# A change to a kernel

A Trainium2 kernel in raw Bass. Each change is traced through the code before it is run; then its result is given, and at the end why.

## The inputs

From the reference program:

~~~python
kernel_name = 'mk_adaln_d2_jaxref_r8_0394e6'
~~~

The reference program's inputs, by name, type and shape:

~~~text
L0_attn_inputs_q: float32 [8, 512, 128]
L0_attn_wq: float32 [128, 128]
L0_attn_bq: float32 [128]
L0_attn_aq: float32 [1]
L0_attn_wk: float32 [128, 128]
L0_attn_bk: float32 [128]
L0_attn_ak: float32 [1]
L0_attn_wv: float32 [128, 128]
L0_attn_bv: float32 [128]
L0_attn_av: float32 [1]
L0_attn_wo: float32 [128, 128]
L0_attn_bo: float32 [128]
L0_ffn_gate_w: float32 [8, 128]
L0_ffn_gate_b: float32 [8]
L0_ffn_rms_w: float32 [8]
L0_ffn_w1: float32 [8, 128, 256]
L0_ffn_b1: float32 [8, 256]
L0_ffn_w2: float32 [8, 256, 128]
L0_ffn_b2: float32 [8, 128]
L0_c: float32 [8, 128]
L0_wmod: float32 [128, 768]
L1_attn_W_q: float32 [128, 128]
L1_attn_W_k: float32 [128, 128]
L1_attn_W_v: float32 [128, 128]
L1_attn_W_o: float32 [128, 128]
L1_attn_W_down_kv: float32 [128, 32]
L1_attn_W_up_k: float32 [32, 128]
L1_attn_W_up_v: float32 [32, 128]
L1_ffn_W1: float32 [512, 128]
L1_ffn_b1: float32 [512]
L1_ffn_W2: float32 [128, 512]
L1_ffn_b2: float32 [128]
L1_ffn_scale: float32 []
L1_c: float32 [8, 128]
L1_wmod: float32 [128, 768]
~~~

## The kernel

This version passes the check below. Parts that the changes do not touch are left out, as marked.

~~~python
import math
from itertools import zip_longest
from contextlib import ExitStack
import numpy as np
import concourse.bass as bass
from concourse import mybir
F32 = mybir.dt.float32
BF16 = mybir.dt.bfloat16
U32 = mybir.dt.uint32
ALU = mybir.AluOpType
ACT = mybir.ActivationFunctionType
AX_X = mybir.AxisListType.X
B, S, D = 8, 512, 128
H, DH = 16, 8
P = 128
NT = S // P
GH = 4
NG = H // GH
GROUPS = B * NG
HEADS = B * H
SPLITS = 3
KROWS = SPLITS * SPLITS * DH
VC = DH + 1
EX, HID = 8, 256
EU = EX * HID // P
MH = 512
MU = MH // P
LN_EPS = 1e-5
ATT_EPS = 1e-5
RMS_EPS = float(np.finfo(np.float32).eps)
NORM_EPS = 1e-6
YAT_BASE = math.sqrt(D) / math.log(1 + D)
DOT_SCALE = 1 / math.sqrt(D)
ZERO_GUARD = 1e-12
SA, CA, GA, SB, CB, GB = range(6)
LAYER = {"B": 0, "D": 1}
LAG = {"B": 3, "D": 2}
UNROLL = 8
OUT_LAG = 7
FILL = 2
PAIR = 2
TURNS = B // PAIR
class Order:
    def __init__(self, eng, sem, base):
        self.eng, self.sem, self.base, self.n = eng, sem, base, 0
    def __call__(self, ins):
        self.n += 1
        ins.then_inc(self.sem, 1)
        self.eng.wait_ge(self.sem, self.base + self.n)
OWN = {"dveA": 32, "dveC": 35, "dveE": 15, "actA": 2, "actC": 3, "actE": 1}
def own_base(eng, ph, i):
    before = sum(OWN[eng + q] * TURNS for q in "ACE"[:"ACE".index(ph)])
    return i * OWN[eng + ph] + before
SCORES0 = 2 * GH * 2 - 7
TURNED0 = 13
BEFORE = {"C": 0, "E": B // PAIR * EU}
XC0 = 1
QUOT0 = 3
PV0 = 2
DOWN0 = 4
STACK = 2 * SPLITS * SPLITS * 16
class At:
    def __init__(self, turn, L):
        self.place = turn * 2
        self.turn = turn + LAYER[L] * (HEADS // UNROLL)
        self.group, self.head = self.turn * 2, self.turn * UNROLL
def build(nc, xT, cT, wmod, wqkv, bqkv, alpha, wo0, bo0, gwT, gb, rms, w1, b1, w2, b2,
# ... lines 68 to 70 left out
    with ctx:
        def sb(name, shape, dt=F32):
            return ctx.enter_context(nc.sbuf_tensor(name, shape, dt))
        sems = {}
        def sem(name):
            if name not in sems:
                sems[name] = ctx.enter_context(nc.semaphore(name))
            return sems[name]
# ... lines 79 to 88 left out
        ident = sb("ident", [P, P])
# ... lines 90 to 95 left out
        w_qkv = sb("w_qkv", [P, 3, D])
        b_qkv = sb("b_qkv", [P, 3])
        al = sb("al", [P, 3])
        s_base = sb("s_base", [P, 3])
        s_yat = sb("s_yat", [P, 3])
        wn = sb("wn", [P, 3])
        wo0_sb = sb("wo0_sb", [P, D])
        bo0_sb = sb("bo0_sb", [P, 1])
        gw_sb = sb("gw_sb", [P, EX])
        gb_sb = sb("gb_sb", [P, EX])
        rms_sb = sb("rms_sb", [P, EX])
        w1_sb = big[:, 46 * S:50 * S].rearrange("p (u c) -> p u c", u=EU)
        b1_sb = sb("b1_sb", [P, EU])
        w2_sb = big[:, 50 * S:54 * S].rearrange("p (u c) -> p u c", u=EU)
        b2_sb = sb("b2_sb", [P, EX])
        b2s = sb("b2s", [P, 1])
        l1w_sb = sb("l1w_sb", [P, 3, D])
# ... lines 113 to 120 left out
        ps = ctx.enter_context(nc.psum_tensor("ps", [P, 8, 512], F32))
        HS = NT * S
        Y = [big[:, n * HS:(n + 1) * HS] for n in range(4)]
        A = [big[:, (4 + n) * HS:(5 + n) * HS] for n in range(2)]
        PT = [big[:, (6 + 4 * n) * HS:(10 + 4 * n) * HS].rearrange("p (j t s) -> p j t s", j=GH, t=NT)
              for n in range(2)]
        class Work:
            def __init__(self, p):
                self.p = p
                self.mb = mbs[:, p, :]
                self.ev = evs[:, p]
                self.tiny = tinies[:, p, :]
                def at(*slots):
                    for n in slots:
                        yield big[:, (23 * p + n) * S:(23 * p + n + 1) * S]
                self.xb, self.xc, self.sq, self.t, self.h = at(0, 1, 2, 5, 6)
                self.rest, self.y = at(14, 14)
                self.vs, self.rs, self.ts = (self.tiny[:, 32 + 4 * n:36 + 4 * n] for n in range(3))
                self.nv, self.c, self.cs = (self.tiny[:, 44 + NT * H * n:44 + NT * H * (n + 1)] for n in range(3))
                self.q, self.k, self.vv, self.den, self.qq, self.kk, self.cx = at(7, 8, 9, 13, 15, 16, 17)
                self.d = list(at(10, 11, 12))
                self.os, self.oT, self.ao, self.kv, self.lat, self.ngb = at(10, 11, 12, 10, 11, 15)
                self.g = list(at(7, 8, 9, 13))
                self.w1e, self.w2e, self.evm, self.ev2, self.res = at(15, 16, 17, 18, 12)
                pair = lambda n: big[:, (23 * p + n) * S:(23 * p + n) * S + SPLITS * S // 2].bitcast(BF16)\
                    .rearrange("p (a s) -> p a s", a=SPLITS)
                self.pq, self.pk = pair(19), pair(21)
            def bank(self, n):
                return ps[:, 4 * self.p + n, :]
            def sem(self, ph, name):
                return sem(f"{ph}{self.p}_{name}")
        tinies = sb("tinies", [P, PAIR, 44 + 3 * NT * H])
        evs = sb("evs", [32, PAIR, 2, P])
# ... lines 154 to 158 left out
        def bank(n):
            return ps[:, n, :]
        block = ctx.enter_context(nc.Block())
        def wait_apart(eng, s, value):
            if not isinstance(value, int):
                value = eng.to_reg(value)
            eng.wait_ge(sem("loaded"), LOADED)
            eng.wait_ge(s, value)
        def in_turns(*steps):
            for _ in zip_longest(*steps):
                pass
        def norm_mean(w):
            nc.tensor.matmul(w.bank(0), mean_w[:, :], w.xb, start=True, stop=True)\
              .then_inc(w.sem("N", "mean"), 1)
        def norm_var(pe, w, n):
            pe.wait_ge(w.sem("N", "sq"), n + 1)
            for t in range(NT):
                last = nc.tensor.matmul(w.bank(1)[:, t:t + 1], w.sq[:, t * P:(t + 1) * P], mean_w[:, 0:1],
                                        start=True, stop=True)
            last.then_inc(w.sem("N", "var"), 1)
        def spread(src, dst):
            for t in range(NT):
                last = nc.tensor.matmul(dst[:, t * P:(t + 1) * P], src(t), ident[:, :], start=True, stop=True)
            return last
        def norm_spread(pe, w, n):
            pe.wait_ge(w.sem("N", "rs"), n + 1)
            spread(lambda t: w.rs[:, t:t + 1].broadcast_to([P, P]), w.bank(1))\
              .then_inc(w.sem("N", "rb"), 1)
        def norm_pe(pe, w, n):
            pe.wait_ge(w.sem("N", "x"), n + (1 - TURNS))
            norm_mean(w)
            yield
            norm_var(pe, w, n)
            yield
            norm_spread(pe, w, n)
            yield
        def norm_act(act, own, w, n):
            act.wait_ge(w.sem("N", "xc"), n + 1 + XC0)
            nc.scalar.activation(w.sq, w.xc, ACT.Square).then_inc(w.sem("N", "sq"), 1)
            yield
            act.wait_ge(w.sem("N", "v"), n + 1)
            own(nc.scalar.activation(w.rs, w.vs, ACT.Ln))
            nc.scalar.activation(w.rs, w.rs, ACT.Exp, scale=-0.5).then_inc(w.sem("N", "r"), 1)
            yield
        def newton(own, v, r, t, done, to=None):
            own(nc.vector.tensor_tensor(t, r, r, ALU.mult))
            own(nc.vector.tensor_tensor(t, t, v, ALU.mult))
            own(nc.vector.tensor_scalar(t, t, -0.5, 1.5, ALU.mult, ALU.add))
            if to is None:
                nc.vector.tensor_tensor(r, r, t, ALU.mult).then_inc(done, 1)
            else:
                wide = lambda a: a.unsqueeze(2).broadcast_to([P, NT * H, DH])
                nc.vector.tensor_tensor(to.rearrange("p (n d) -> p n d", d=DH), wide(r), wide(t), ALU.mult)\
                  .then_inc(done, 1)
        def norm_dve(dve, own, w, n, shift, gain):
            dve.wait_ge(w.sem("N", "mean"), n + 1)
            nc.vector.tensor_tensor(w.xc, w.xb, w.bank(0), ALU.subtract).then_inc(w.sem("N", "xc"), 1)
            yield
            dve.wait_ge(w.sem("N", "var"), n + 1)
            nc.vector.tensor_scalar(w.vs, w.bank(1)[:, 0:NT], LN_EPS, None, ALU.add).then_inc(w.sem("N", "v"), 1)
            yield
            dve.wait_ge(w.sem("N", "r"), n + 1)
            newton(own, w.vs, w.rs, w.ts, w.sem("N", "rs"))
            yield
            dve.wait_ge(w.sem("N", "rb"), n + 1)
            own(nc.vector.tensor_tensor(w.h, w.xc, w.bank(1), ALU.mult))
            nc.vector.tensor_scalar(w.h, w.h, w.mb[:, gain:gain + 1], w.mb[:, shift:shift + 1],
                                    ALU.mult, ALU.add).then_inc(w.sem("N", "h"), 1)
            yield
        def split(own, w, src, dst, done):
            own(nc.vector.tensor_copy(dst[:, 0, :], src))
            own(nc.vector.tensor_tensor(w.rest, src, dst[:, 0, :], ALU.subtract))
            own(nc.vector.tensor_copy(dst[:, 1, :], w.rest))
            own(nc.vector.tensor_tensor(w.rest, w.rest, dst[:, 1, :], ALU.subtract))
            nc.vector.tensor_copy(dst[:, 2, :], w.rest).then_inc(done, 1)
        def store_parts(act, ph, w, i):
            for o in range(2):
                wait_apart(act, w.sem(ph, ("pq", "pk")[o]), i + 1 + o)
                for a in range(SPLITS):
                    dst = parts["AC".index(ph), o, bass.ds(i * PAIR + w.p, 1), :, a, :, :]
                    act.dma_start(dst.rearrange("o h d t -> (o h) d t"), (w.pq, w.pk)[o][:, a, :])\
                       .then_inc(w.sem(ph, "stored"), 16)
        def parts_stored(eng, ph):
            for w in work:
                eng.wait_ge(w.sem(ph, "stored"), 16 + TURNS * 2 * SPLITS * 16)
        def load_x(sp, src, w, i, norms):
            wait_apart(sp, w.sem("N", "xc"), norms)
            sp.dma_start(w.xb, src[:, bass.ts(i * PAIR + w.p, S)]).then_inc(w.sem("N", "load"), 16)
        def values_to_groups(own, w, i, n):
            by = w.bank(n).rearrange("p (t g j d) -> p g t j d", t=NT, g=NG, j=GH)
            for g in range(NG):
                own(nc.vector.tensor_copy(vall[:, bass.ds(i * (PAIR * NG) + (w.p * NG + g), 1), :, :, 0:DH]
                                          .rearrange("p o t j d -> p (o t) j d"), by[:, g]))
        def batch_in_pool(pool, ph, w, i, done, with_out):
            wait_apart(pool, done, i + 1)
            nc.gpsimd.tensor_copy(w.mb, mod[:, bass.ds(i * PAIR + w.p, 1), :].rearrange("p o m -> p (o m)"))\
              .then_inc(w.sem("N", "mb"), 1)
            if with_out:
                for g in range(NG):
                    nc.gpsimd.tensor_copy(
                        w.os.rearrange("p (t g c) -> p t g c", t=NT, g=NG)[:, :, g, :],
                        oall[:, bass.ds(i * (PAIR * NG) + (w.p * NG + g), 1), :, :].rearrange("p o t c -> p (o t) c"))\
                      .then_inc(w.sem("O", "os"), 1)
        def attn_out_pe(pe, ph, w, i, n, wo):
            pe.wait_ge(w.sem("O", "os"), n * NG + NG)
            for t in range(NT):
                last = nc.tensor.transpose(w.bank(0)[:, t * P:(t + 1) * P], w.os[:, t * P:(t + 1) * P],
                                           ident[:, :])
            last.then_inc(w.sem("O", "oT"), 1)
            yield
            pe.wait_ge(w.sem("O", "oTs"), n + 1)
            nc.tensor.matmul(w.bank(1), wo[:, :], w.oT, start=True, stop=True)\
              .then_inc(w.sem("O", "ao"), 1)
            yield
        def attn_out_dve(dve, own, ph, w, i, n, bias, gate):
            dve.wait_ge(w.sem("O", "oT"), n + 1)
            nc.vector.tensor_copy(w.oT, w.bank(0)).then_inc(w.sem("O", "oTs"), 1)
            yield
            dve.wait_ge(w.sem("N", "mb"), i + (TURNS * "ACE".index(ph) + 1))
            dve.wait_ge(w.sem("N", "load"), i * 16 + (TURNS * "ACE".index(ph) + 1) * 16)
            dve.wait_ge(w.sem("O", "ao"), n + 1)
            own(nc.vector.tensor_scalar(w.ao, w.bank(1), bias, w.mb[:, gate:gate + 1], ALU.add, ALU.mult))
            nc.vector.tensor_tensor(w.xb, w.xb, w.ao, ALU.add).then_inc(w.sem("N", "x"), 1)
            yield
        def mlp_pe(pe, ph, w, i, n, up, down):
            def rise(u):
                if u >= 2:
                    pe.wait_ge(w.sem("O", "gelu"), i * n + (BEFORE[ph] + u - 1))
                nc.tensor.matmul(w.bank(u % 2), up(u), w.h, start=True, stop=True)\
                  .then_inc(w.sem("O", "up"), 1)
            rise(0)
            rise(1)
            yield
            for u in range(n):
                if u + 2 < n:
                    rise(u + 2)
                pe.wait_ge(w.sem("O", "gelu"), i * n + (BEFORE[ph] + u + 1))
                nc.tensor.matmul(w.bank(2), down(u), w.g[u % 4], start=(u == 0), stop=(u == n - 1))\
                  .then_inc(w.sem("O", "down"), 1)
                yield
        def mlp_act(act, ph, w, i, n, bias):
            for u in range(n):
                act.wait_ge(w.sem("O", "down"), i * n + (BEFORE[ph] + u + 1))
                act.wait_ge(w.sem("O", "up"), i * n + (BEFORE[ph] + u + 1))
                nc.scalar.activation(w.g[u % 4], w.bank(u % 2), ACT.Gelu, bias=bias[:, u:u + 1])\
                  .then_inc(w.sem("O", "gelu"), 1)
                yield
        def each_slot(eng, L, slot, late=0):
            for turn in range(FILL):
                for s in range(UNROLL):
                    slot(s, At(turn, L), lambda n, turn=turn: turn * UNROLL + n >= 0)
            with eng.Fori(FILL, HEADS // UNROLL) as i:
                at = At(i, L)
                for s in range(UNROLL):
                    slot(s, at, lambda n: True)
            end = At(HEADS // UNROLL, L)
            for s in range(LAG[L] + OUT_LAG + late):
                slot(s, end, lambda n: n < 0)
        def attn_sp(sp, L):
            src_of = [parts[LAYER[L], o].rearrange("b (g j) a d t -> (b g) j a d t", g=NG) for o in range(2)]
            with sp.Fori(0, GROUPS // 2) as i:
                for g in range(2):
                    sp.wait_ge(sem("scores"), At(i, L).head * 2 + (8 * g + 1))
                    for a in range(SPLITS):
                        for r in range(SPLITS):
                            row = (a * SPLITS + r) * DH
                            for o, st, part in ((0, qst, r), (1, kst, a)):
                                src = src_of[o][bass.ds(i * 2 + g, 1), :, part, :, :]
                                sp.dma_start(st[row:row + DH, g, :, :], src.rearrange("o j d t -> d (o j) t"))\
                                  .then_inc(sem(f"stack{g}"), 16)
        def attn_pool(pool, L):
            with pool.Fori(0, GROUPS // 2) as i:
                for g in range(2):
                    wait_apart(pool, sem("pv"), At(i, L).group + (g + 1))
                    nc.gpsimd.tensor_copy(
                        vg[:, g, :, :, 0:VC],
                        vall[:, bass.ds(i * 2 + g, 1), :, :, :].rearrange("p o t j c -> p (o t) j c"))\
                      .then_inc(sem("vg"), 1)
        def attn_pe(pe, L, wait_read):
            def scores(n, chunks, at):
                par = (n // GH) % 2
                if n % GH == 0 and chunks[0] == 0:
                    pe.wait_ge(sem(f"stack{par}"), at.turn * STACK + STACK)
                for c in chunks:
                    wait_read(n, c, at)
                    for t in (2 * c, 2 * c + 1):
                        last = nc.tensor.matmul(bank(t), qst[:, par, n % GH, t * P:(t + 1) * P],
                                                kst[:, par, n % GH, :], start=True, stop=True)
                    last.then_inc(sem("scores"), 1)
            def transposes(n, kts, at):
                if kts[0] == 0:
                    pe.wait_ge(sem("probs"), at.head + (n + 1))
                for kt in kts:
                    pe.wait_ge(sem(f"evac{kt % 2}"), at.head * 2 + (2 * n + kt // 2 + 1))
                    for t in range(NT):
                        last = nc.tensor.transpose(ps[:, 4 + kt % 2, t * P:(t + 1) * P],
                                                   Y[n % 4][:, t * S + kt * P:t * S + (kt + 1) * P], ident[:, :])
                    last.then_inc(sem("turned"), 1)
            def values(n, kt, at):
                g, par = n // GH, (n // GH) % 2
                if kt == 0:
                    for k in range(2):
                        pe.wait_ge(sem(f"evac{k}"), at.head * 2 + (8 * g + 9))
                    pe.wait_ge(sem("vg"), at.group + (g + 1))
                    pe.wait_ge(sem("pvs"), at.group + (g + 1))
                for j in range(GH):
                    last = nc.tensor.matmul(ps[32 * j:32 * j + 32, 6, :], vg[:, par, kt, j, :], PT[par][:, j, kt, :],
                                            start=(kt == 0), stop=(kt == NT - 1))
                if kt == NT - 1:
                    last.then_inc(sem("pv"), 1)
            def by_token(n, at):
                g, par = n // GH, (n // GH) % 2
                pe.wait_ge(sem("pvs"), at.group + (g + 2))
                pe.wait_ge(sem("out"), at.group + (g + 1))
                for t in range(NT):
                    last = nc.tensor.transpose(ps[:, 7, t * P:(t + 1) * P], pvs[:, par, t * P:(t + 1) * P],
                                               ident[:, :])
                last.then_inc(sem("pvT"), 1)
# ... lines 377 to 391 left out
        def group_out_dve(dve, L, n, at, on):
# ... lines 393 to 397 left out
            if n % GH == 2 and on(m):
                dve.wait_ge(sem("pvT"), at.group + (g + 1))
                by = bank(7).rearrange("p (m c) -> p m c", c=32)
                nc.vector.reciprocal(rec[:, par, :], by[:, :, DH]).then_inc(sem("rec"), 1)
                dve.wait_ge(sem("rec"), at.group + (g + 1))
                dst = oall[:, bass.ds(at.place + g, 1), :, :].rearrange("p o t (j d) -> p (o t j) d", d=DH)
# ... lines 404 to 406 left out
        def attn1_act(act):
            def slot(s, at, on):
                if on(s):
                    act.wait_ge(sem("turned"), at.head * 4 + (4 * s + 1))
                    for c in range(2):
                        act.wait_ge(sem("scores"), at.head * 2 + (2 * s + c + 1 + SCORES0))
                        nc.scalar.activation(Y[s % 4][:, c * 2 * S:(c + 1) * 2 * S],
                                             ps[:, 2 * c:2 * c + 2, :].rearrange("p a s -> p (a s)"),
                                             ACT.Square).then_inc(sem("scored"), 1)
                n = s - 1
                if on(n):
                    act.wait_ge(sem("abs"), at.head + (n + 1))
                    nc.scalar.activation(A[n % 2], A[n % 2], ACT.Ln).then_inc(sem("ln"), 1)
                    act.wait_ge(sem("ln"), at.head + (n + 1))
                    nc.scalar.activation(A[n % 2], A[n % 2], ACT.Exp, scale=-2.0).then_inc(sem("inv"), 1)
                n = s - 2
                if on(n):
                    act.wait_ge(sem("bias"), at.head + (n + 1))
                    for t in range(NT):
                        sl = Y[n % 4][:, t * S:(t + 1) * S]
# ... lines 427 to 429 left out
        def attn1_dve(dve):
            def evac(n, kt, at):
                dve.wait_ge(sem("turned"), at.head * 4 + (4 * n + kt + 1 + TURNED0))
                nc.vector.tensor_copy(PT[(n // GH) % 2][:, n % GH, kt, :], bank(4 + kt % 2))\
                  .then_inc(sem(f"evac{kt % 2}"), 1)
            def slot(s, at, on):
                if on(s):
                    dve.wait_ge(sem("scored"), at.head * 2 + (2 * s + 4))
                    nc.vector.tensor_scalar(Y[s % 4], Y[s % 4], 1.0, ZERO_GUARD, ALU.subtract, ALU.subtract)\
                      .then_inc(sem("den"), 1)
                    dve.wait_ge(sem("den"), at.head + (s + 1))
                    nc.vector.tensor_scalar(A[s % 2].bitcast(U32), Y[s % 4].bitcast(U32), 0x7fffffff, None,
                                            ALU.bitwise_and).then_inc(sem("abs"), 1)
# ... lines 443 to 457 left out
                if on(n):
                    dve.wait_ge(sem("quot"), at.head * 4 + (4 * n + 4 + QUOT0))
                    nc.vector.tensor_scalar(nb[:, n % 4, :], mx[:, n % 4, :], -0.5, None, ALU.mult)\
                      .then_inc(sem("bias"), 1)
            each_slot(dve, "B", slot)
        def attn2_act(act):
            def slot(s, at, on):
                for t in range(NT):
                    n = s - 1
                    if on(n):
                        if t == 0:
                            act.wait_ge(sem("bias"), at.head + (n + 1))
                        sl = Y[n % 4][:, t * S:(t + 1) * S]
                        ins = nc.scalar.activation(sl, sl, ACT.Exp, bias=nb[:, n % 4, t:t + 1], scale=DOT_SCALE)
# ... lines 472 to 479 left out
        def attn2_dve(dve):
            def slot(s, at, on):
# ... lines 482 to 494 left out
                if on(s):
                    dve.wait_ge(sem("quot"), at.head * 4 + (4 * s + 4 + QUOT0))
                    nc.vector.tensor_scalar(nb[:, s % 4, :], mx[:, s % 4, :], -DOT_SCALE, None, ALU.mult)\
                      .then_inc(sem("bias"), 1)
                group_out_dve(dve, "D", s - 2, at, on)
            each_slot(dve, "D", slot)
# ... lines 501 to 509 left out
        LOADED = 16 * len(loads)
        @block.sync
        def _(sp):
            for dst, src in loads:
                sp.dma_start(dst, src).then_inc(sem("loaded"), 16)
            sp.wait_ge(sem("modps"), 1)
            with sp.Fori(0, TURNS) as i:
# ... lines 517 to 521 left out
            sp.wait_ge(sem("out"), GROUPS + 1)
            sp.dma_start(w1_sb, w1).then_inc(sem("experts"), 16)
            sp.dma_start(w2_sb, w2).then_inc(sem("experts"), 16)
            with sp.Fori(0, TURNS) as i:
                for w in work:
                    wait_apart(sp, w.sem("C", "xst"), i * 16 + 16)
# ... lines 528 to 530 left out
                    sp.dma_start(x1[:, bass.ts(i * PAIR + w.p, S)], w.xb).then_inc(w.sem("C", "xst"), 16)
            parts_stored(sp, "C")
            for w in work:
                sp.wait_ge(w.sem("C", "xst"), 16 + 16 * TURNS)
# ... lines 535 to 546 left out
        def _(pool):
# ... lines 548 to 559 left out
            pool.wait_ge(sem("base"), 1)
            nc.gpsimd.tensor_tensor(s_yat[:, :], s_base[:, :], al[:, :], ALU.pow).then_inc(sem("yat"), 1)
            pool.wait_ge(sem("mod"), 1)
            with pool.Fori(0, TURNS) as i:
                for w in work:
                    batch_in_pool(pool, "A", w, i, w.sem("A", "pk"), False)
            for w in work:
                pool.wait_ge(w.sem("A", "pk"), TURNS + 1)
# ... lines 568 to 572 left out
                    batch_in_pool(pool, "C", w, i, w.sem("C", "pk"), True)
            for w in work:
                pool.wait_ge(w.sem("C", "pk"), TURNS + 1)
            attn_pool(pool, "D")
            pool.wait_ge(sem("out"), 2 * GROUPS + 1)
            with pool.Fori(0, TURNS) as i:
                for w in work:
                    batch_in_pool(pool, "E", w, i, w.sem("E", "res"), True)
        def first_guess(act, own, ready, v, r, done, i):
            act.wait_ge(ready, i + 1)
            own(nc.scalar.activation(r, v, ACT.Ln))
            nc.scalar.activation(r, r, ACT.Exp, scale=-0.5).then_inc(done, 1)
        def a_act(act, w, i):
            own = Order(act, w.sem("N", "act"), own_base("act", "A", i))
            yield from norm_act(act, own, w, i)
            act.wait_ge(w.sem("N", "h"), i + 1)
            nc.scalar.activation(w.sq, w.h, ACT.Square).then_inc(w.sem("A", "h2"), 1)
            act.wait_ge(w.sem("A", "dot"), i + 1)
            for j in range(3):
                nc.scalar.activation(w.d[j], w.bank(1 + j), ACT.Square).then_inc(w.sem("A", "d2"), 1)
            yield
            act.wait_ge(w.sem("A", "qkv"), i * 3 + 1)
            nc.scalar.activation(w.qq, w.q, ACT.Square).then_inc(w.sem("A", "qq"), 1)
            act.wait_ge(w.sem("A", "qkv"), i * 3 + 2)
            nc.scalar.activation(w.kk, w.k, ACT.Square).then_inc(w.sem("A", "qq"), 1)
            yield
            first_guess(act, own, w.sem("A", "nv"), w.nv, w.c, w.sem("A", "c"), i)
            yield
            store_parts(act, "A", w, i)
            assert own.n == OWN["actA"]
        def c_act(act, w, i):
            own = Order(act, w.sem("N", "act"), own_base("act", "C", i))
            yield from norm_act(act, own, w, i * 2 + TURNS)
            first_guess(act, own, w.sem("C", "ms"), w.tiny[:, 0:4], w.tiny[:, 4:8], w.sem("C", "rms"), i)
            yield
            act.wait_ge(w.sem("C", "lm"), i + 1)
            nc.scalar.activation(w.t[:, 32:64], w.t[:, 0:32], ACT.Exp, scale=2.0).then_inc(w.sem("C", "le"), 1)
            yield
            yield from mlp_act(act, "C", w, i, EU, b1_sb)
            if w.p == 0:
                nc.scalar.preload_act_table_set("natural_log_exp_and_others")
            yield from norm_act(act, own, w, i * 2 + (TURNS + 1))
            store_parts(act, "C", w, i)
            assert own.n == OWN["actC"]
        def e_act(act, w, i):
            own = Order(act, w.sem("N", "act"), own_base("act", "E", i))
            yield from norm_act(act, own, w, i + 3 * TURNS)
            yield from mlp_act(act, "E", w, i, MU, mb1_sb)
            assert own.n == OWN["actE"]
        @block.scalar
        def _(act):
            act.wait_ge(sem("loaded"), LOADED)
            nc.scalar.preload_act_table_set("natural_log_exp_and_others")
            nc.scalar.activation(sil[:, 0], c_sb[:, :, :], ACT.Exp, scale=-1.0).then_inc(sem("sil_e"), 1)
            with act.Fori(0, TURNS) as i:
                in_turns(*(a_act(act, w, i) for w in work))
# ... lines 629 to 637 left out
        def a_pe(pe, w, i):
# ... lines 639 to 648 left out
            last.then_inc(w.sem("A", "dot"), 1)
            pe.wait_ge(w.sem("A", "h2"), i + 1)
            nc.tensor.matmul(w.bank(0), ones[:, :], w.sq, start=True, stop=True).then_inc(w.sem("A", "n2"), 1)
            yield
            pe.wait_ge(w.sem("A", "s2"), i + 1)
            for t in range(NT):
                last = nc.tensor.matmul(w.bank(0)[:, t * H:(t + 1) * H], w.qq[:, t * P:(t + 1) * P],
                                        blk[:, bass.DynSlice(0, H, step=DH)], start=True, stop=True)
            last.then_inc(w.sem("A", "nn"), 1)
            pe.wait_ge(w.sem("A", "qkv"), i * 3 + 3)
            for t in range(NT):
                last = nc.tensor.transpose(w.bank(1)[:, t * P:(t + 1) * P], w.vv[:, t * P:(t + 1) * P], ident[:, :])
            last.then_inc(w.sem("A", "vt"), 1)
            yield
            pe.wait_ge(w.sem("A", "cs"), i + 1)
            spread(lambda t: w.cx[:, t * P:(t + 1) * P], w.bank(2)).then_inc(w.sem("A", "cb"), 1)
        def c_pe(pe, w, i):
            yield from attn_out_pe(pe, "C", w, i, i, wo0_sb)
            yield from norm_pe(pe, w, i * 2 + TURNS)
            pe.wait_ge(w.sem("N", "h"), i * 2 + (TURNS + 1))
            for t in range(NT):
                last = nc.tensor.matmul(w.bank(2)[:, t * EX:(t + 1) * EX], w.h[:, t * P:(t + 1) * P], gw_sb[:, :],
                                        start=True, stop=True)
            last.then_inc(w.sem("C", "lg"), 1)
            yield
            pe.wait_ge(w.sem("C", "ng"), i + 1)
            for t in range(NT):
                last = nc.tensor.matmul(w.bank(3)[:, t * P:(t + 1) * P],
                                        w.tiny[:, 12 + t:13 + t].broadcast_to([P, P]), ident[:, :],
                                        start=True, stop=True)
            last.then_inc(w.sem("C", "ngb"), 1)
            yield
            pe.wait_ge(sem("experts"), 32)
            yield from mlp_pe(pe, "C", w, i, EU, lambda u: w1_sb[:, u, :], lambda u: w2_sb[:, u, :])
            yield from norm_pe(pe, w, i * 2 + (TURNS + 1))
            pe.wait_ge(w.sem("N", "h"), i * 2 + (TURNS + 2))
            nc.tensor.matmul(w.bank(3), l1w_sb[:, 1, :], w.h, start=True, stop=False)
            nc.tensor.matmul(w.bank(3), l1w_sb[:, 2, :], w.h, start=False, stop=True).then_inc(w.sem("C", "kv"), 1)
            nc.tensor.matmul(w.bank(2), l1w_sb[:, 0, :], w.h, start=True, stop=True).then_inc(w.sem("C", "qp"), 1)
            yield
            pe.wait_ge(w.sem("C", "kvs"), i + 1)
            nc.tensor.matmul(w.bank(0)[0:32, :], dn_sb[:, :], w.kv, start=True, stop=True).then_inc(w.sem("C", "lat"), 1)
            yield
            pe.wait_ge(w.sem("C", "lats"), i + 1)
            nc.tensor.matmul(w.bank(1), up_sb[:, 0, :], w.lat[0:32, :], start=True, stop=True)
            for t in range(NT):
                last = nc.tensor.matmul(w.bank(3)[:, t * P:(t + 1) * P], w.lat[0:32, t * P:(t + 1) * P],
                                        up_sb[:, 1, :], start=True, stop=True)
            last.then_inc(w.sem("C", "rec"), 1)
        def e_pe(pe, w, i):
            yield from attn_out_pe(pe, "E", w, i, i + TURNS, wo1_sb)
            yield from norm_pe(pe, w, i + 3 * TURNS)
            pe.wait_ge(w.sem("N", "h"), i + (3 * TURNS + 1))
            for k in range(2):
                last = nc.tensor.transpose(w.bank(2)[0:32, k * P:(k + 1) * P], w.h[:, 1 + k:33 + k], ident[:, :])
            last.then_inc(w.sem("E", "rows"), 1)
            yield
# ... lines 706 to 716 left out
        def _(pe):
# ... lines 718 to 722 left out
            last.then_inc(sem("modps"), 1)
            pe.wait_ge(sem("wsq"), 1)
            for j in range(3):
                last = nc.tensor.matmul(ps[:, 4, j:j + 1], work[0].d[0][:, j * D:(j + 1) * D], ones[:, 0:1],
                                        start=True, stop=True)
            last.then_inc(sem("wn"), 1)
            pe.wait_ge(sem("wns"), 1)
            with pe.Fori(0, TURNS) as i:
                in_turns(*(a_pe(pe, w, i) for w in work))
            pe.wait_ge(sem("zeros"), 4)
            attn_pe(pe, "B", lambda n, c, at: pe.wait_ge(sem("scored"), at.head * 2 + (2 * n + c + 1)))
            with pe.Fori(0, TURNS) as i:
                in_turns(*(c_pe(pe, w, i) for w in work))
            attn_pe(pe, "D", lambda n, c, at: pe.wait_ge(sem("quot"), at.head * 4 + (4 * n + 2 * c + 1)))
            with pe.Fori(0, TURNS) as i:
                in_turns(*(e_pe(pe, w, i) for w in work))
        def a_dve(dve, w, i):
            own = Order(dve, w.sem("N", "dve"), own_base("dve", "A", i))
            dve.wait_ge(w.sem("N", "mb"), i + 1)
            dve.wait_ge(w.sem("N", "load"), i * 16 + 16)
            yield from norm_dve(dve, own, w, i, SA, CA)
            dve.wait_ge(w.sem("A", "n2"), i + 1)
            dve.wait_ge(w.sem("A", "d2"), i * 3 + 3)
            for j, dst in enumerate((w.q, w.k, w.vv)):
                own(nc.vector.tensor_scalar(w.den, w.bank(0), wn[:, j:j + 1], None, ALU.add))
                own(nc.vector.scalar_tensor_tensor(w.y, w.bank(1 + j), -2.0, w.den, ALU.mult, ALU.add))
                own(nc.vector.reciprocal(w.den, w.y))
                own(nc.vector.tensor_tensor(w.y, w.d[j], w.den, ALU.mult))
                nc.vector.tensor_scalar(dst, w.y, b_qkv[:, j:j + 1], s_yat[:, j:j + 1],
                                        ALU.add, ALU.mult).then_inc(w.sem("A", "qkv"), 1)
            dve.wait_ge(w.sem("A", "qq"), i * 2 + 2)
            nc.vector.tensor_tensor(w.qq, w.qq, w.kk, ALU.add).then_inc(w.sem("A", "s2"), 1)
            yield
            dve.wait_ge(w.sem("A", "nn"), i + 1)
            nc.vector.tensor_scalar(w.nv, w.bank(0)[:, 0:NT * H], ATT_EPS, 0.5, ALU.add, ALU.mult)\
              .then_inc(w.sem("A", "nv"), 1)
            yield
            dve.wait_ge(w.sem("A", "c"), i + 1)
            newton(own, w.nv, w.c, w.cs, w.sem("A", "cs"), w.cx)
            dve.wait_ge(w.sem("A", "vt"), i + 1)
            values_to_groups(own, w, i, 1)
            yield
            dve.wait_ge(w.sem("A", "cb"), i + 1)
            own(nc.vector.tensor_tensor(w.q, w.q, w.bank(2), ALU.mult))
            dve.wait_ge(w.sem("A", "stored"), i * (2 * SPLITS * 16) + 16)
            split(own, w, w.q, w.pq, w.sem("A", "pq"))
            dve.wait_ge(w.sem("A", "pq"), i + 1)
            split(own, w, w.k, w.pk, w.sem("A", "pk"))
            assert own.n == OWN["dveA"]
        def c_dve(dve, w, i):
            own = Order(dve, w.sem("N", "dve"), own_base("dve", "C", i))
            yield from attn_out_dve(dve, own, "C", w, i, i, bo0_sb[:, 0:1], GA)
            yield from norm_dve(dve, own, w, i * 2 + TURNS, SB, CB)
            lg = w.t[:, 0:32].rearrange("p (t e) -> p t e", e=EX)
            l2 = w.t[:, 32:64].rearrange("p (t e) -> p t e", e=EX)
            tiny = w.tiny
            by_expert = lambda v: v[:, :].unsqueeze(1).broadcast_to([P, NT, EX])
            by_token = lambda c: tiny[:, c:c + NT].unsqueeze(2).broadcast_to([P, NT, EX])
            dve.wait_ge(w.sem("C", "lg"), i + 1)
            own(nc.vector.tensor_tensor(lg, w.bank(2)[:, 0:32].rearrange("p (t e) -> p t e", e=EX),
                                        by_expert(gb_sb), ALU.add))
            own(nc.vector.tensor_tensor(l2, lg, lg, ALU.mult))
            own(nc.vector.reduce_sum(tiny[:, 8:12], l2, axis=AX_X))
            nc.vector.tensor_scalar(tiny[:, 0:4], tiny[:, 8:12], 1 / EX, RMS_EPS, ALU.mult, ALU.add)\
              .then_inc(w.sem("C", "ms"), 1)
            yield
            dve.wait_ge(w.sem("C", "rms"), i + 1)
            newton(own, tiny[:, 0:4], tiny[:, 4:8], tiny[:, 16:20], w.sem("C", "rm"))
            dve.wait_ge(w.sem("C", "rm"), i + 1)
            own(nc.vector.tensor_tensor(lg, lg, by_token(4), ALU.mult))
            own(nc.vector.tensor_tensor(lg, lg, by_expert(rms_sb), ALU.mult))
            own(nc.vector.reduce_max(tiny[:, 8:12], lg, axis=AX_X))
            nc.vector.tensor_tensor(lg, lg, by_token(8), ALU.subtract).then_inc(w.sem("C", "lm"), 1)
            yield
            dve.wait_ge(w.sem("C", "le"), i + 1)
            own(nc.vector.reduce_sum(tiny[:, 16:20], l2, axis=AX_X))
            own(nc.vector.tensor_scalar(tiny[:, 16:20], tiny[:, 16:20], NORM_EPS, 1.0, ALU.mult, ALU.add))
            nc.vector.reciprocal(tiny[:, 12:16], tiny[:, 16:20]).then_inc(w.sem("C", "ng"), 1)
            yield
            dve.wait_ge(w.sem("C", "ngb"), i + 1)
            own(nc.vector.tensor_copy(w.ngb, w.bank(3)))
            yield
            dve.wait_ge(w.sem("O", "down"), i * EU + (EU + DOWN0))
            own(nc.vector.tensor_scalar(w.y, w.bank(2), b2s[:, 0:1], None, ALU.add))
            own(nc.vector.tensor_tensor(w.y, w.y, w.ngb, ALU.mult))
            nc.vector.scalar_tensor_tensor(w.xb, w.y, w.mb[:, GB:GB + 1], w.xb, ALU.mult, ALU.add)\
              .then_inc(w.sem("N", "x"), 1)
            yield
            yield from norm_dve(dve, own, w, i * 2 + (TURNS + 1), 6 + SA, 6 + CA)
            dve.wait_ge(w.sem("C", "kv"), i + 1)
            nc.vector.tensor_copy(w.kv, w.bank(3)).then_inc(w.sem("C", "kvs"), 1)
            yield
            dve.wait_ge(w.sem("C", "lat"), i + 1)
            nc.vector.tensor_copy(w.lat[0:32, :], w.bank(0)[0:32, :]).then_inc(w.sem("C", "lats"), 1)
            dve.wait_ge(w.sem("C", "qp"), i + 1)
            dve.wait_ge(w.sem("C", "stored"), i * (2 * SPLITS * 16) + 16)
            split(own, w, w.bank(2), w.pq, w.sem("C", "pq"))
            dve.wait_ge(w.sem("C", "pq"), i + 1)
            yield
            dve.wait_ge(w.sem("C", "rec"), i + 1)
            values_to_groups(own, w, i, 3)
            split(own, w, w.bank(1), w.pk, w.sem("C", "pk"))
            assert own.n == OWN["dveC"]
        def e_dve(dve, w, i):
            own = Order(dve, w.sem("N", "dve"), own_base("dve", "E", i))
            yield from attn_out_dve(dve, own, "E", w, i, i + TURNS, 0.0, 6 + GA)
            yield from norm_dve(dve, own, w, i + 3 * TURNS, 6 + SB, 6 + CB)
            dve.wait_ge(w.sem("E", "rows"), i + 1)
            own(nc.vector.tensor_copy(w.ev, w.bank(2)[0:32, 0:2 * P].rearrange("p (k c) -> p k c", k=2)))
# ... lines 832 to 849 left out
            yield
            dve.wait_ge(w.sem("O", "down"), i * MU + (BEFORE["E"] + MU + DOWN0))
            own(nc.vector.tensor_scalar(w.y, w.bank(2), mb2_sb[:, 0:1], w.mb[:, 6 + GB:7 + GB], ALU.add, ALU.mult))
            dve.wait_ge(w.sem("E", "outd"), i * 16 + 16)
            nc.vector.tensor_tensor(w.res, w.y, w.xb, ALU.add).then_inc(w.sem("E", "res"), 1)
            assert own.n == OWN["dveE"]
        @block.vector
        def _(dve):
            nc.vector.memset(qst[:, :, :, :], 0.0).then_inc(sem("zeros"), 1)
            nc.vector.memset(kst[:, :, :, :], 0.0).then_inc(sem("zeros"), 1)
            dve.wait_ge(sem("loaded"), LOADED)
            own = Order(dve, sem("P_dve"), 0)
            dve.wait_ge(sem("sil_e"), 1)
            own(nc.vector.tensor_scalar(sil[:, 1], sil[:, 0], 1.0, None, ALU.add))
            own(nc.vector.reciprocal(sil[:, 2], sil[:, 1]))
            nc.vector.tensor_tensor(sil[:, 3], c_sb[:, :, :], sil[:, 2], ALU.mult).then_inc(sem("sil"), 1)
            nc.vector.tensor_tensor(work[0].d[0][:, 0:3 * D].rearrange("p (j d) -> p j d", j=3), w_qkv[:, :, :],
                                    w_qkv[:, :, :], ALU.mult).then_inc(sem("wsq"), 1)
            dve.wait_ge(sem("modps"), 1)
            own(nc.vector.tensor_copy(mod[:, :, :].rearrange("p b m -> p m b"),
                                      ps[:, 0, 0:12 * B].rearrange("p (m b) -> p m b", b=B)))
            for m in (CA, CB, 6 + CA, 6 + CB):
                own(nc.vector.tensor_scalar(mod[:, :, m], mod[:, :, m], 1.0, None, ALU.add))
            for m in (GA, GB, 6 + GA, 6 + GB):
                g, size, sign = mod[:, :, m], tinies[:, 0, 0:B], tinies[:, 0, B:2 * B]
                own(nc.vector.tensor_scalar(size, g, -1.0, 0.25, ALU.mult, ALU.max))
                own(nc.vector.tensor_tensor(size, size, g, ALU.max))
                own(nc.vector.tensor_scalar(sign, g, 0.0, 2.0, ALU.is_ge, ALU.mult))
                own(nc.vector.tensor_scalar(sign, sign, -1.0, None, ALU.add))
                own(nc.vector.tensor_tensor(g, size, sign, ALU.mult))
            nc.vector.reduce_sum(b2s[:, :], b2_sb[:, :], axis=AX_X).then_inc(sem("mod"), 1)
            dve.wait_ge(sem("wn"), 1)
            nc.vector.tensor_scalar(wn[:, :], ps[:, 4, 0:3], ATT_EPS, None, ALU.add).then_inc(sem("wns"), 1)
            dve.wait_ge(sem("mod"), 1)
            dve.wait_ge(sem("wns"), 1)
# ... lines 885 to 893 left out
def kernel(**inputs):
# ... lines 895 to 929 left out
    for name, v in lay.items():
        arrays[f"in_{name}"] = np.ascontiguousarray(v)
        args[name] = nc.dram_tensor(f"in_{name}", v.shape, mybir.dt.from_np(v.dtype), kind="ExternalInput").ap()
    x1 = nc.dram_tensor("x1", (D, B * S), F32, kind="Internal").ap()
    parts = nc.dram_tensor("parts", (2, 2, B, H, SPLITS, DH, S), BF16, kind="Internal").ap()
    out = nc.dram_tensor("out_0", (D, B * S), F32, kind="ExternalOutput").ap()
# ... lines 936 to 939 left out
~~~

## The check

Each version is built for the chip and then run in the instruction-level simulator with its race detector on. The run must end, and the outputs must be finite and agree with the reference within bounds. A version can fail by a data race, a semaphore race, a deadlock, NaN or inf, wrong values, a read of memory that it has not written, or a refusal by the build. The simulator fills memory that was never written with NaN and refuses most reads of bytes that still belong to an earlier tile.

## Change 1, to the kernel above

~~~diff
--- before.py
+++ after.py
@@ -38,6 +38,7 @@
 UNROLL = 8
 OUT_LAG = 7
 FILL = 2
+GATE_ACT, GATE_PE = 2, 6
 PAIR = 2
 TURNS = B // PAIR
 class Order:
@@ -47,7 +48,7 @@
         self.n += 1
         ins.then_inc(self.sem, 1)
         self.eng.wait_ge(self.sem, self.base + self.n)
-OWN = {"dveA": 32, "dveC": 35, "dveE": 15, "actA": 2, "actC": 3, "actE": 1}
+OWN = {"dveA": 33, "dveC": 35, "dveE": 15, "actA": 8, "actC": 3, "actE": 1}
 def own_base(eng, ph, i):
     before = sum(OWN[eng + q] * TURNS for q in "ACE"[:"ACE".index(ph)])
     return i * OWN[eng + ph] + before
@@ -137,8 +138,8 @@
                 self.rest, self.y = at(14, 14)
                 self.vs, self.rs, self.ts = (self.tiny[:, 32 + 4 * n:36 + 4 * n] for n in range(3))
                 self.nv, self.c, self.cs = (self.tiny[:, 44 + NT * H * n:44 + NT * H * (n + 1)] for n in range(3))
-                self.q, self.k, self.vv, self.den, self.qq, self.kk, self.cx = at(7, 8, 9, 13, 15, 16, 17)
-                self.d = list(at(10, 11, 12))
+                self.q, self.k, self.vv, self.n2, self.qq, self.kk, self.cx = at(7, 8, 9, 17, 15, 16, 17)
+                self.d, self.yd, self.z = list(at(10, 11, 12)), list(at(3, 4, 13)), list(at(14, 18, 5))
                 self.os, self.oT, self.ao, self.kv, self.lat, self.ngb = at(10, 11, 12, 10, 11, 15)
                 self.g = list(at(7, 8, 9, 13))
                 self.w1e, self.w2e, self.evm, self.ev2, self.res = at(15, 16, 17, 18, 12)
@@ -280,7 +281,7 @@
             own(nc.vector.tensor_scalar(w.ao, w.bank(1), bias, w.mb[:, gate:gate + 1], ALU.add, ALU.mult))
             nc.vector.tensor_tensor(w.xb, w.xb, w.ao, ALU.add).then_inc(w.sem("N", "x"), 1)
             yield
-        def mlp_pe(pe, ph, w, i, n, up, down):
+        def mlp_pe(pe, ph, w, i, n, up, down, aside=None):
             def rise(u):
                 if u >= 2:
                     pe.wait_ge(w.sem("O", "gelu"), i * n + (BEFORE[ph] + u - 1))
@@ -290,14 +291,18 @@
             rise(1)
             yield
             for u in range(n):
+                if u == GATE_PE and aside:
+                    yield from aside
                 if u + 2 < n:
                     rise(u + 2)
                 pe.wait_ge(w.sem("O", "gelu"), i * n + (BEFORE[ph] + u + 1))
                 nc.tensor.matmul(w.bank(2), down(u), w.g[u % 4], start=(u == 0), stop=(u == n - 1))\
                   .then_inc(w.sem("O", "down"), 1)
                 yield
-        def mlp_act(act, ph, w, i, n, bias):
+        def mlp_act(act, ph, w, i, n, bias, aside=None):
             for u in range(n):
+                if u == GATE_ACT and aside:
+                    yield from aside
                 act.wait_ge(w.sem("O", "down"), i * n + (BEFORE[ph] + u + 1))
                 act.wait_ge(w.sem("O", "up"), i * n + (BEFORE[ph] + u + 1))
                 nc.scalar.activation(w.g[u % 4], w.bank(u % 2), ACT.Gelu, bias=bias[:, u:u + 1])\
@@ -589,8 +594,15 @@
             nc.scalar.activation(w.sq, w.h, ACT.Square).then_inc(w.sem("A", "h2"), 1)
             act.wait_ge(w.sem("A", "dot"), i + 1)
             for j in range(3):
-                nc.scalar.activation(w.d[j], w.bank(1 + j), ACT.Square).then_inc(w.sem("A", "d2"), 1)
-            yield
+                nc.scalar.activation(w.d[j], w.bank(1 + j), ACT.Square, scale=0.5)\
+                  .then_inc(w.sem("A", "d2"), 1)
+            yield
+            for j in range(3):
+                act.wait_ge(w.sem("A", "y"), i * 3 + (j + 1))
+                own(nc.scalar.activation(w.z[j], w.yd[j], ACT.Square))
+                own(nc.scalar.activation(w.z[j], w.z[j], ACT.Ln))
+                nc.scalar.activation(w.z[j], w.z[j], ACT.Exp, scale=-1.0).then_inc(w.sem("A", "z"), 1)
+                yield
             act.wait_ge(w.sem("A", "qkv"), i * 3 + 1)
             nc.scalar.activation(w.qq, w.q, ACT.Square).then_inc(w.sem("A", "qq"), 1)
             act.wait_ge(w.sem("A", "qkv"), i * 3 + 2)
@@ -603,12 +615,15 @@
         def c_act(act, w, i):
             own = Order(act, w.sem("N", "act"), own_base("act", "C", i))
             yield from norm_act(act, own, w, i * 2 + TURNS)
-            first_guess(act, own, w.sem("C", "ms"), w.tiny[:, 0:4], w.tiny[:, 4:8], w.sem("C", "rms"), i)
-            yield
-            act.wait_ge(w.sem("C", "lm"), i + 1)
-            nc.scalar.activation(w.t[:, 32:64], w.t[:, 0:32], ACT.Exp, scale=2.0).then_inc(w.sem("C", "le"), 1)
-            yield
-            yield from mlp_act(act, "C", w, i, EU, b1_sb)
+            def gate():
+                if w.p == 0:
+                    nc.scalar.preload_act_table_set("natural_log_exp_and_others")
+                first_guess(act, own, w.sem("C", "ms"), w.tiny[:, 0:4], w.tiny[:, 4:8], w.sem("C", "rms"), i)
+                yield
+                act.wait_ge(w.sem("C", "lm"), i + 1)
+                nc.scalar.activation(w.t[:, 32:64], w.t[:, 0:32], ACT.Exp, scale=2.0).then_inc(w.sem("C", "le"), 1)
+                yield
+            yield from mlp_act(act, "C", w, i, EU, b1_sb, gate())
             if w.p == 0:
                 nc.scalar.preload_act_table_set("natural_log_exp_and_others")
             yield from norm_act(act, own, w, i * 2 + (TURNS + 1))
@@ -667,29 +682,31 @@
             yield from norm_pe(pe, w, i * 2 + TURNS)
             pe.wait_ge(w.sem("N", "h"), i * 2 + (TURNS + 1))
             for t in range(NT):
-                last = nc.tensor.matmul(w.bank(2)[:, t * EX:(t + 1) * EX], w.h[:, t * P:(t + 1) * P], gw_sb[:, :],
+                last = nc.tensor.matmul(w.bank(3)[:, t * EX:(t + 1) * EX], w.h[:, t * P:(t + 1) * P], gw_sb[:, :],
                                         start=True, stop=True)
             last.then_inc(w.sem("C", "lg"), 1)
             yield
-            pe.wait_ge(w.sem("C", "ng"), i + 1)
-            for t in range(NT):
-                last = nc.tensor.matmul(w.bank(3)[:, t * P:(t + 1) * P],
-                                        w.tiny[:, 12 + t:13 + t].broadcast_to([P, P]), ident[:, :],
-                                        start=True, stop=True)
-            last.then_inc(w.sem("C", "ngb"), 1)
-            yield
+            def gate():
+                pe.wait_ge(w.sem("C", "ng"), i + 1)
+                for t in range(NT):
+                    last = nc.tensor.matmul(w.bank(3)[:, t * P:(t + 1) * P],
+                                            w.tiny[:, 12 + t:13 + t].broadcast_to([P, P]), ident[:, :],
+                                            start=True, stop=True)
+                last.then_inc(w.sem("C", "ngb"), 1)
+                yield
             pe.wait_ge(sem("experts"), 32)
-            yield from mlp_pe(pe, "C", w, i, EU, lambda u: w1_sb[:, u, :], lambda u: w2_sb[:, u, :])
+            yield from mlp_pe(pe, "C", w, i, EU, lambda u: w1_sb[:, u, :], lambda u: w2_sb[:, u, :],
+                              gate())
             yield from norm_pe(pe, w, i * 2 + (TURNS + 1))
             pe.wait_ge(w.sem("N", "h"), i * 2 + (TURNS + 2))
             nc.tensor.matmul(w.bank(3), l1w_sb[:, 1, :], w.h, start=True, stop=False)
-            nc.tensor.matmul(w.bank(3), l1w_sb[:, 2, :], w.h, start=False, stop=True).then_inc(w.sem("C", "kv"), 1)
-            nc.tensor.matmul(w.bank(2), l1w_sb[:, 0, :], w.h, start=True, stop=True).then_inc(w.sem("C", "qp"), 1)
-            yield
-            pe.wait_ge(w.sem("C", "kvs"), i + 1)
+            nc.tensor.matmul(w.bank(3), l1w_sb[:, 2, :], w.h, start=False, stop=True).then_inc(w.sem("C", "kvq"), 1)
+            nc.tensor.matmul(w.bank(2), l1w_sb[:, 0, :], w.h, start=True, stop=True).then_inc(w.sem("C", "kvq"), 1)
+            yield
+            pe.wait_ge(w.sem("C", "copied"), i * 2 + 1)
             nc.tensor.matmul(w.bank(0)[0:32, :], dn_sb[:, :], w.kv, start=True, stop=True).then_inc(w.sem("C", "lat"), 1)
             yield
-            pe.wait_ge(w.sem("C", "lats"), i + 1)
+            pe.wait_ge(w.sem("C", "copied"), i * 2 + 2)
             nc.tensor.matmul(w.bank(1), up_sb[:, 0, :], w.lat[0:32, :], start=True, stop=True)
             for t in range(NT):
                 last = nc.tensor.matmul(w.bank(3)[:, t * P:(t + 1) * P], w.lat[0:32, t * P:(t + 1) * P],
@@ -742,14 +759,31 @@
             dve.wait_ge(w.sem("N", "load"), i * 16 + 16)
             yield from norm_dve(dve, own, w, i, SA, CA)
             dve.wait_ge(w.sem("A", "n2"), i + 1)
-            dve.wait_ge(w.sem("A", "d2"), i * 3 + 3)
-            for j, dst in enumerate((w.q, w.k, w.vv)):
-                own(nc.vector.tensor_scalar(w.den, w.bank(0), wn[:, j:j + 1], None, ALU.add))
-                own(nc.vector.scalar_tensor_tensor(w.y, w.bank(1 + j), -2.0, w.den, ALU.mult, ALU.add))
-                own(nc.vector.reciprocal(w.den, w.y))
-                own(nc.vector.tensor_tensor(w.y, w.d[j], w.den, ALU.mult))
-                nc.vector.tensor_scalar(dst, w.y, b_qkv[:, j:j + 1], s_yat[:, j:j + 1],
+            def denominator(j):
+                dve.wait_ge(w.sem("A", "d2"), i * 3 + (j + 1))
+                nc.vector.scalar_tensor_tensor(w.yd[j], w.bank(1 + j), wn[:, j:j + 1], w.n2, ALU.add, ALU.add)\
+                  .then_inc(w.sem("A", "y"), 1)
+            def quotient(j):
+                y, z = w.yd[j], w.z[j]
+                dve.wait_ge(w.sem("A", "z"), i * 3 + (j + 1))
+                own(nc.vector.tensor_tensor(z, y, z, ALU.mult))
+                own(nc.vector.tensor_tensor(y, y, z, ALU.mult))
+                own(nc.vector.scalar_tensor_tensor(z, y, 2.0, z, ALU.subtract, ALU.mult))
+                own(nc.vector.scalar_tensor_tensor(y, w.d[j], -1.0, z, ALU.mult, ALU.mult))
+                nc.vector.tensor_scalar((w.q, w.k, w.vv)[j], y, b_qkv[:, j:j + 1], s_yat[:, j:j + 1],
                                         ALU.add, ALU.mult).then_inc(w.sem("A", "qkv"), 1)
+            own(nc.vector.tensor_copy(w.n2, w.bank(0)))
+            denominator(0)
+            yield
+            denominator(1)
+            yield
+            quotient(0)
+            yield
+            denominator(2)
+            quotient(1)
+            yield
+            quotient(2)
+            yield
             dve.wait_ge(w.sem("A", "qq"), i * 2 + 2)
             nc.vector.tensor_tensor(w.qq, w.qq, w.kk, ALU.add).then_inc(w.sem("A", "s2"), 1)
             yield
@@ -779,7 +813,7 @@
             by_expert = lambda v: v[:, :].unsqueeze(1).broadcast_to([P, NT, EX])
             by_token = lambda c: tiny[:, c:c + NT].unsqueeze(2).broadcast_to([P, NT, EX])
             dve.wait_ge(w.sem("C", "lg"), i + 1)
-            own(nc.vector.tensor_tensor(lg, w.bank(2)[:, 0:32].rearrange("p (t e) -> p t e", e=EX),
+            own(nc.vector.tensor_tensor(lg, w.bank(3)[:, 0:32].rearrange("p (t e) -> p t e", e=EX),
                                         by_expert(gb_sb), ALU.add))
             own(nc.vector.tensor_tensor(l2, lg, lg, ALU.mult))
             own(nc.vector.reduce_sum(tiny[:, 8:12], l2, axis=AX_X))
@@ -809,12 +843,12 @@
               .then_inc(w.sem("N", "x"), 1)
             yield
             yield from norm_dve(dve, own, w, i * 2 + (TURNS + 1), 6 + SA, 6 + CA)
-            dve.wait_ge(w.sem("C", "kv"), i + 1)
-            nc.vector.tensor_copy(w.kv, w.bank(3)).then_inc(w.sem("C", "kvs"), 1)
+            dve.wait_ge(w.sem("C", "kvq"), i * 2 + 1)
+            nc.vector.tensor_copy(w.kv, w.bank(3)).then_inc(w.sem("C", "copied"), 1)
             yield
             dve.wait_ge(w.sem("C", "lat"), i + 1)
-            nc.vector.tensor_copy(w.lat[0:32, :], w.bank(0)[0:32, :]).then_inc(w.sem("C", "lats"), 1)
-            dve.wait_ge(w.sem("C", "qp"), i + 1)
+            nc.vector.tensor_copy(w.lat[0:32, :], w.bank(0)[0:32, :]).then_inc(w.sem("C", "copied"), 1)
+            dve.wait_ge(w.sem("C", "kvq"), i * 2 + 2)
             dve.wait_ge(w.sem("C", "stored"), i * (2 * SPLITS * 16) + 16)
             split(own, w, w.bank(2), w.pq, w.sem("C", "pq"))
             dve.wait_ge(w.sem("C", "pq"), i + 1)
@@ -865,6 +899,8 @@
             nc.vector.tensor_tensor(sil[:, 3], c_sb[:, :, :], sil[:, 2], ALU.mult).then_inc(sem("sil"), 1)
             nc.vector.tensor_tensor(work[0].d[0][:, 0:3 * D].rearrange("p (j d) -> p j d", j=3), w_qkv[:, :, :],
                                     w_qkv[:, :, :], ALU.mult).then_inc(sem("wsq"), 1)
+            dve.wait_ge(sem("wsq"), 1)
+            own(nc.vector.tensor_scalar(w_qkv[:, :, :], w_qkv[:, :, :], -2.0, None, ALU.mult))
             dve.wait_ge(sem("modps"), 1)
             own(nc.vector.tensor_copy(mod[:, :, :].rearrange("p b m -> p m b"),
                                       ps[:, 0, 0:12 * B].rearrange("p (m b) -> p m b", b=B)))
~~~

### Trace

1. Hunks in order.
 - `GATE_ACT, GATE_PE = 2, 6`: positions for the gate inside the MLP loops.
 - `OWN`: dveA 32→33, actA 2→8.
 - `Work`: `den` goes; `n2` at slot 17 (also `cx`), `yd` at 3, 4, 13, `z` at 14, 18, 5.
 - `mlp_pe`/`mlp_act`: optional generator `aside`.
 - `a_act`: squares with `scale=0.5`, then Square/Ln/Exp into `z[j]`; semaphores `y`, `z`.
 - `c_act`: first guess and `le` moved inside the MLP.
 - `c_pe`: logits to bank 3, `ngb` moved inside the MLP; `kv`/`qp` become `kvq`, `kvs`/`lats` become `copied`.
 - `a_dve`: `denominator`/`quotient`. `c_dve`: bank 3, renamed waits. Preamble: `w_qkv` times -2.

2. Own counts. dveA: norm 3+1=4, `n2` copy 1, quotients 3*4=12, newton 3, `values_to_groups` 4, `w.q` product 1, two splits 8: 33. actA: Ln 1, 3*2=6, first guess 1: 8. actC: 1+1+1=3, now emitted norm, gate, norm. `Order` counts in emission order for each work, so the waits match. Both asserts hold.

3. Algebra. Is the value still dot²/y? The hidden dot matmuls (a_pe is partly left out) take their weights from `w_qkv`, now times -2, so bank 1+j holds -2·dot. `Square, scale=0.5` gives dot². `yd = bank + wn + n2` equals the former `-2*dot + (n2 + wn)`. `z = exp(-ln(y²))` = 1/y². Then z=y·z≈1/y, y=y·z≈1, z=(y-2)·z≈-1/y with a Newton correction, and y=(d·-1)·z = dot²/y. The signs agree, and the correction removes the table error to second order.

4. `w_qkv` in place. Could PE read it before the scaling? The squared copy reads the old value; `dve.wait_ge(sem("wsq"), 1)` orders that read before the write. `own(...)` waits for the write. DVE issues the `wns` increment after that, and PE does `pe.wait_ge(sem("wns"), 1)` before the first `a_pe`. `wn` comes from `d[0]`, the unscaled squares. Closed.

5. PSUM in phase A. The Trainium skill's PSUM page makes a concurrent ACT read and DVE read of one bank × quadrant a collision. The old wait was `i*3 + 3`; now `denominator(j)` waits `i*3 + (j + 1)`. At i=0, j=0: d2≥1, so ACT has finished bank 1 and may be in bank 2 while DVE reads bank 1. At i=3, j=2: d2≥12, finished with bank 3. ScalarE is strict FIFO, and each increment sits on its Square, so the count names the right one. PE writes bank 0 next after `s2`, and bank 1 after `qkv` 3i+3, both later than every denominator. The denominator has one PSUM tensor; `wn` is a pointer and `n2` is SBUF, which is legal.

6. RAW and WAR on `yd`, `z`, `d`. ACT reads `yd[j]` after `y`≥3i+j+1; DVE overwrites it after `z`≥3i+j+1, which follows ACT's own-waited Square. Within the quotient each dependent op is wrapped in `own`; the last reads `y` after its own wait. `n2` is own-waited before `denominator(0)`. `d[j]` is read after DVE's earlier d2 wait for that j. In trip i+1 ACT writes `d[j]` after `dot`, which follows `h`, from a DVE that has done trip i's quotients.

7. Aliases. Slot 14 is `z[0]`, `rest` and `y`: in trip i the split follows `quotient(0)`; in trip i+1 ACT's Square waits for `y`, incremented by DVE after both splits, and the last split op lies ahead of that increment on the FIFO, with `own` waits between. Slot 17: `cx` is written by newton after all reads of `n2`; PE's reads of `cx` end with `cb`, awaited before DVE reaches the next `n2` copy. Slot 5 is `t`, used in phase C only. Slots 3, 4, 18 have no other printed phase A user; what the left-out lines place in `big` is not seen. Phase B's Y and A regions cover them after `parts_stored`, which follows all quotients through `pq`/`pk`.

8. Deadlock in phase A with both works in turn. ACT segments: a3 (h2, d2), a4–a6 (z0–z2), a7 (qq), a8 (c). DVE: d5 den0, d6 den1, d7 quot0, d8 den2 and quot1, d9 quot2, d10 s2. a4 needs d5; d5 needs a3 and `n2`. d7 needs a4; a5 needs d6. a6 of work 0 needs d8 of work 0, behind d7 of work 1, which needs a4 of work 1, earlier than a5. d8's quotient needs a5; d9 needs a6; a7 needs d7 and d8; d10 needs a7. PE's `s2` and `qkv` waits follow d10 and d9. No cycle for either work.

9. Phase C gate on PE and ACT. PE: lg, then rise 0 and 1, u=0..5, then `ng`/`ngb`, then u=6..15. ACT: u=0, u=1, first guess, `le`, then u=2. First guess needs `ms`, from `lg`, which PE issued before the MLP. `le` needs `lm`, which needs `rms`. ACT u=2 then needs up 3, risen at PE's u=0, which needs only gelu 1. PE u=2 needs gelu 3, after `le`. At PE u=6, `ng` needs only `le`, already behind ACT. ACT u=7 needs up 8, risen at PE u=5; u=8 needs the rise after the gate. No ACT segment before that depends on `ngb`. No cycle, and pairing of works keeps both in step.

10. Does starting the MLP earlier drop an order? Removing the `ng` wait before `rise(0)` leaves `N h`: banks 0 and 1 were last read by DVE for `xc` and `h`, earlier than or at `h`. Gelu writes slots 7, 8, 9, 13, guarded by `down` with its four credits: at i=1, u=0 the wait 17 means real down 13, the last reader of `g[0]`. Logits use slot 5, `ngb` slot 15, neither in `g`. `h` is unchanged until the second norm, which waits for `down`.

11. Bank 3. lg is read by DVE before `ms`; `ngb` matmuls wait `ng`, later on DVE. In trip i+1 lg overwrites bank 3 after `N h`, later on DVE than `values_to_groups(own, w, i, 3)`. The down sum in bank 2 stays open across the gate, whose `start=True` clears bank 3 only. The previous split's read of bank 2 also precedes the next `h`.

12. `kvq` and `copied`: is a wait met by the wrong increment? PE's two `kvq` increments complete in program order; 2i+1 is kv, 2i+2 is qp. `copied` comes from DVE alone, the second behind `lat`, which needs the first. Semaphores per work: `y`, `z` added; four names become two; no growth.

13. Nothing fails on the printed lines. The riskiest new access is DVE's read of bank 1+j while ACT is still squaring others, closed by `dve.wait_ge(w.sem("A", "d2"), i * 3 + (j + 1))`. What remains is the unseen layout of `big` and the tolerance. The forecast is a pass.

Verdict before the run: it passes the check (chance of passing: 88 in 100).

### Result

The version passed the check.

## Why change 1 passed

A near version failed with a data race:

~~~text
PsumBankConflict: PSUM bank conflict (core 0): DVE READ(ps) and the earlier Activation READ(ps) both use PSUM bank 1, partitions 0-31, and nothing orders them: the earlier instruction is Activation instruction #9 and engine DVE is only synchronized with Activation instructions through #8.
Prior Instruction I-796 : ACT Activation wait:S[A0_dot]>=R[Activation_tmp_779] out=[dt.float32@big_set+5120:[[28672, 128], [1, 512]]] in=[dt.float32@ps_set+512:[[4096, 128], [1, 512]], 0, 0.5, 0] func=ActivationFunctionType.Square 
[cut]
~~~

From that version to this one:

~~~diff
--- before.py
+++ after.py
@@ -595,5 +595,8 @@
             act.wait_ge(w.sem("A", "dot"), i + 1)
             for j in range(3):
-                nc.scalar.activation(w.d[j], w.bank(1 + j), ACT.Square, scale=0.5)
+                nc.scalar.activation(w.d[j], w.bank(1 + j), ACT.Square, scale=0.5)\
+                  .then_inc(w.sem("A", "d2"), 1)
+            yield
+            for j in range(3):
                 act.wait_ge(w.sem("A", "y"), i * 3 + (j + 1))
                 own(nc.scalar.activation(w.z[j], w.yd[j], ACT.Square))
@@ -680,5 +683,5 @@
             pe.wait_ge(w.sem("N", "h"), i * 2 + (TURNS + 1))
             for t in range(NT):
-                last = nc.tensor.matmul(w.bank(2)[:, t * EX:(t + 1) * EX], w.h[:, t * P:(t + 1) * P], gw_sb[:, :],
+                last = nc.tensor.matmul(w.bank(3)[:, t * EX:(t + 1) * EX], w.h[:, t * P:(t + 1) * P], gw_sb[:, :],
                                         start=True, stop=True)
             last.then_inc(w.sem("C", "lg"), 1)
@@ -758,4 +761,5 @@
             dve.wait_ge(w.sem("A", "n2"), i + 1)
             def denominator(j):
+                dve.wait_ge(w.sem("A", "d2"), i * 3 + (j + 1))
                 nc.vector.scalar_tensor_tensor(w.yd[j], w.bank(1 + j), wn[:, j:j + 1], w.n2, ALU.add, ALU.add)\
                   .then_inc(w.sem("A", "y"), 1)
@@ -810,5 +814,5 @@
             by_token = lambda c: tiny[:, c:c + NT].unsqueeze(2).broadcast_to([P, NT, EX])
             dve.wait_ge(w.sem("C", "lg"), i + 1)
-            own(nc.vector.tensor_tensor(lg, w.bank(2)[:, 0:32].rearrange("p (t e) -> p t e", e=EX),
+            own(nc.vector.tensor_tensor(lg, w.bank(3)[:, 0:32].rearrange("p (t e) -> p t e", e=EX),
                                         by_expert(gb_sb), ALU.add))
             own(nc.vector.tensor_tensor(l2, lg, lg, ALU.mult))
~~~

The easiest place to break was PSUM banks 1 to 3 in phase A. `a_act` squares `w.bank(1 + j)` on ScalarE, and `denominator(j)` reads the same bank on VectorE. Both are reads, yet the Trainium skill's PSUM page says that two different engines on one bank and quadrant at once collide, reads against reads included. That rule decides the case, and the message enforces it.

`dve.wait_ge(w.sem("A", "d2"), i * 3 + (j + 1))` keeps it right. The increment sits on each Square, and ScalarE is strict FIFO, so the count 3i+j+1 means that the Square of bank 1+j is done.

The near version had neither the `d2` increment nor this wait. Its message names "PSUM bank 1, partitions 0-31", the earlier Activation I-796 (a Square with scale 0.5, waiting on `A0_dot`), a DVE read, and DVE synchronized only through Activation instruction #8. The DVE instruction is cut from the message; likely it is the `scalar_tensor_tensor` of `denominator(0)`. The base kernel was protected by `dve.wait_ge(w.sem("A", "d2"), i * 3 + 3)`.

The near version also read `yd` on ScalarE in the same loop as the Square, whereas this version squares all three banks first.

The trace in hindsight. The forecast was right. Step 5 decided it, with the count of `d2`.

Step 8 holds as written: "a7 needs d7 and d8" because `quotient(1)` stands in d8. Step 7 is wrong in one point: "Phase B's Y and A regions cover them" holds for work 0 only. Slots 3, 4 and 18 of work 1 are slots 26, 27 and 41 of `big`, which lie in `PT`. The printed writer of `PT` is `evac` on DVE, which comes after DVE's quotients, so the verdict does not change.

Steps 3 and 7 rest on left-out lines: the dot matmuls of `a_pe`, and what the left-out lines place in `big`. The pass settles both for the simulator, as well as the tolerance doubt of step 13. Chip behaviour: not run.

To carry over. When an all-at-once wait is split per bank, check that each engine's read of a PSUM bank is still ordered after another engine's read of that bank.
